# A change to a kernel

A Trainium2 kernel in raw Bass. Each change is traced through the code before it is run; then its result is given, and at the end why.

## The inputs

From the reference program:

~~~python
kernel_name = 'mk_decoder_postln_d1_seqx_r2_bb03a1'
~~~

The reference program's inputs, by name, type and shape:

~~~text
x: float32 [4, 1024, 512]
ctx_1024: float32 [4, 1024, 512]
mask_Bx1xSxS2_ik1: int32 [4, 1, 1024, 1024]
L0_attn_Wq: float32 [512, 512]
L0_attn_bq: float32 [512]
L0_attn_Wk: float32 [512, 512]
L0_attn_bk: float32 [512]
L0_attn_Wv: float32 [512, 512]
L0_attn_bv: float32 [512]
L0_attn_Wf: float32 [512, 512]
L0_attn_bf: float32 [512]
L0_ffn_w_gate: float32 [1536, 512]
L0_ffn_w_up: float32 [1536, 512]
L0_ffn_w_down: float32 [512, 1536]
~~~

## The kernel

This version passes the check below. Parts that the changes do not touch are left out, as marked.

~~~python
from contextlib import ExitStack
import numpy as np
import concourse.bass as bass
from concourse import mybir
F32 = mybir.dt.float32
F16 = mybir.dt.float16
BF16 = mybir.dt.bfloat16
I32 = mybir.dt.int32
I16 = mybir.dt.int16
U16 = mybir.dt.uint16
ALU = mybir.AluOpType
ACT = mybir.ActivationFunctionType
# ... lines 13 to 15 left out
P = 128
B, S, D = 4, 1024, 512
H, HD = 16, 32
# ... lines 19 to 22 left out
ST = S // P
GT = 512
NG = T // GT
TG = GT // P
VW = 2 * HD + 1
# ... lines 28 to 35 left out
class Kit:
# ... lines 37 to 43 left out
    def sb(self, name, shape, dt):
        return self.ctx.enter_context(self.nc.sbuf_tensor(name, shape, dt))
    def ps(self, name, shape, dt=F32):
        return self.ctx.enter_context(self.nc.psum_tensor(name, shape, dt))
# ... lines 48 to 69 left out
class Turner:
    def __init__(self, kit, name, c):
        self.bank = [kit.ps(f"{name}_t{i}", [P, GT]) for i in range(2)]
# ... lines 73 to 94 left out
def preparation_phase(nc, c, x, Wq, bq, Wk, bk, Wv, bv, qk_dram, v_dram, context, k2_dram, v2_dram,
# ... lines 96 to 99 left out
    with ExitStack() as ctx:
        kit = Kit(nc, ctx)
        sb, sem = kit.sb, kit.sem
# ... lines 103 to 112 left out
        v65 = sb("v65", [P, H, 2 * TG, VW], F16)
        cs = [sb(f"cs{v}", [P, TG, D], F32) for v in range(2)]
        ch, cl = sb("ch", [P, KT, GT], F16), sb("cl", [P, KT, GT], F16)
        u65 = sb("u65", [P, H, 2 * TG, VW], F16)
# ... lines 117 to 120 left out
        nk = sb("nk_tiles", [P, ST, TG, P], F16)
# ... lines 122 to 129 left out
        acc = [kit.ps(f"qkv_acc{i}", [P, GT]) for i in range(4)]
        mask_t = kit.ps("mask_t", [P, ST, P], F16)
        w_t = kit.ps("g_t", [P, KT, P])
# ... lines 133 to 143 left out
        spread = lambda t: t[:].unsqueeze(2).to_broadcast([P, NB, 32])
# ... lines 145 to 152 left out
        with nc.Block() as block:
            @block.sync
            def _(sp):
                def load_mask(t, j):
                    sp.dma_start(m32[j], mask[ds(t % (B * ST) * P, P), :]).then_inc(m_in[j], 16)
# ... lines 158 to 180 left out
                with sp.Fori(0, NG // 2) as i:
                    for v in range(2):
# ... lines 183 to 185 left out
                        for e in ORDER:
# ... lines 187 to 214 left out
                            if kind == "w" and weight_tile(v, n) is not None:
# ... lines 216 to 238 left out
            def _(pe):
# ... lines 240 to 242 left out
                with pe.Fori(0, NG // 2) as i:
                    for v in range(2):
                        g = i * 2 + v
                        pe.wait_ge(tr.lo_done, x_bank(g - 1, KT) + 2)
                        for e in ORDER:
                            kind, n = e[0], int(e[1:])
                            if kind == "o":
# ... lines 250 to 252 left out
                                if n < 8:
                                    m, j = slice(n % 4 * P, n % 4 * P + P), n // 4
                                    terms = [(a[:, k, m], b[:, k, :]) for k in range(KT)
                                             for a, b in ((wh[j], xh[v]), (wh[j], xl[v]), (wl[j], xh[v]))]
                                else:
                                    t = slice((n - 8) * P, (n - 8) * P + P)
# ... lines 259 to 267 left out
                            if kind == "m":
                                pe.wait_ge(m_made, (g * TG + n) * 2 + 2)
                                pe.wait_ge(m_copied, g * TG + n)
                                for k in range(ST):
                                    mm = nc.tensor.transpose(mask_t[:, k, :], nq[n][:, k * P:(k + 1) * P], c["idh"][:])
                                mm.then_inc(m_turned, 1)
                            if kind == "w" and weight_tile(v, n) is not None:
# ... lines 275 to 281 left out
            def _(act):
# ... lines 283 to 294 left out
                with act.Fori(0, NG // 2) as i:
                    for v in range(2):
                        g = i * 2 + v
                        for e in ORDER:
                            kind, n = e[0], int(e[1:])
                            if kind == "o" and n < 8:
                                act.wait_ge(summed, g * NO + n + 1)
                                act.wait_ge(l_done, g * NO + max(n + 1, 4))
                                nc.scalar.activation(y32[:, n % 4], acc[n % 4][:], ACT.Identity, scale=1.0 / WSCALE,
# ... lines 304 to 320 left out
                            if kind == "w" and weight_tile(v, n) is not None:
# ... lines 322 to 326 left out
            def _(dve):
# ... lines 328 to 330 left out
                def split_projection(j):
                    src = w32[j]
                    dve.wait_ge(w_in[j], 16 * KT)
                    nc.vector.tensor_scalar(src[:], src[:], WSCALE, None, ALU.mult).then_inc(one, 1)
# ... lines 335 to 343 left out
                def quantise(i, k):
# ... lines 345 to 349 left out
                    nc.vector.tensor_scalar(wscale[:], wscale[:], 1.0 / 7.0, 1e-12, ALU.mult, ALU.max).then_inc(g_steps, 1)
# ... lines 351 to 353 left out
                    nc.vector.tensor_tensor(blocks(wr), blocks(w[k % NW]), spread(winv), ALU.mult).then_inc(g_steps, 1)
# ... lines 355 to 357 left out
                    nc.vector.tensor_tensor(blocks(wq[k % NW]), blocks(wr), spread(wscale), ALU.mult).then_inc(g_quant, 1)
                def mask_inputs(g, v, n):
# ... lines 360 to 364 left out
                    nc.vector.tensor_scalar(mb[n], m32[n], 0.0, -BIG * BIG, ALU.is_equal, ALU.mult).then_inc(m_made, 1)
                    nc.vector.tensor_scalar(nq[n], m32[n], 0.0, -BIG, ALU.is_equal, ALU.mult).then_inc(m_made, 1)
# ... lines 367 to 374 left out
                with dve.Fori(0, NG // 2) as i:
                    for v in range(2):
                        g = i * 2 + v
                        for e in ORDER:
                            kind, n = e[0], int(e[1:])
                            if kind == "o":
                                for a in AHEAD.get(n, "").split():
                                    if a[0] == "m":
                                        mask_inputs(g, v, int(a[1:]))
                                    elif weight_tile(v, int(a[1:])) is not None:
# ... lines 385 to 390 left out
                                else:
# ... lines 392 to 396 left out
                                    nc.vector.scalar_tensor_tensor(out=y32[:, tt], in0=acc[n % 4][:], scalar=1.0 / WSCALE, in1=bvb[:],
                                                                   op0=ALU.mult, op1=ALU.add).then_inc(y_done, 1)
                                    dve.wait_ge(y_done, g * NO + n + 5)
                                    if v == 0:
                                        dve.wait_ge(v_out, i * 16)
                                    nc.vector.tensor_copy(v65[:, :, v * TG + tt, 0:HD], by_head(y32[:, tt])).then_inc(h_done, 1)
                            if kind == "c":
                                tr.lo(nc, dve, ctx_bank(g, n), n, ch, cl)
                            if kind == "x":
                                tr.lo(nc, dve, x_bank(g, n), n, xh[1 - v], xl[1 - v])
                            if kind == "w" and weight_tile(v, n) is not None:
                                k = weight_tile(v, n)
                                dve.wait_ge(g_hi, i * WT + k + 1)
                                nc.vector.scalar_tensor_tensor(out=gl[k % NW], in0=w_t[:], scalar=FSCALE, in1=gh[k % NW],
                                                               op0=ALU.mult, op1=ALU.subtract).then_inc(g_lo, 1)
            @block.gpsimd
            def _(pool):
                pool.wait_ge(b_in, 16 * 10)
                nc.gpsimd.partition_broadcast(bvb[:], bvr[:]).then_inc(b_all, 1)
                with pool.Fori(0, NG // 2) as i:
                    for v in range(2):
                        g = i * 2 + v
                        for e in ORDER:
                            kind, n = e[0], int(e[1:])
                            if kind == "o":
                                pool.wait_ge(h_done, g * NO + n + 1)
                                if n < 8:
                                    nc.gpsimd.tensor_tensor(qk[:, n // 4, 1, n % 4], y32[:, n % 4], qk[:, n // 4, 0, n % 4],
                                                            ALU.subtract).then_inc(l_done, 1)
                                else:
                                    tt = n - 8
                                    nc.gpsimd.tensor_tensor(v65[:, :, v * TG + tt, HD + 1:VW], by_head(y32[:, tt]),
                                                            v65[:, :, v * TG + tt, 0:HD], ALU.subtract).then_inc(l_done, 1)
                            if kind == "u":
                                pool.wait_ge(uh_done, g * TG + n + 1)
                                nc.gpsimd.tensor_tensor(u65[:, :, v * TG + n, HD + 1:VW], by_head(cs[v][:, n]),
                                                        u65[:, :, v * TG + n, 0:HD], ALU.subtract).then_inc(ul_done, 1)
NQK = 4
UH = ST
INPUT = tuple(range(ST))
BIG_FIRST = (7, 0, 6, 1, 5, 2, 4, 3), (0, 7, 1, 6, 2, 5, 3, 4)
SCALE = 2
HB = 4
NI = B * H // HB
TURN = 4
PRIME = 3 * UH
PAIR = 2
def attention_phase(nc, c, name, causal, q_dram, k_dram, v_dram, out_dram, mb_dram=None, nm_dram=None, place_dram=None, kept=None, spare=None):
    with ExitStack() as ctx:
        kit = Kit(nc, ctx)
        SLEAD, ELEAD, NPP = 19, 6, 4
        NPR = PAIR * NPP
        PW = PAIR * S
        sem = lambda n: kit.sem(f"{name}_{n}")
        sb = lambda n, s, d: kit.sb(f"{name}_{n}", s, d)
        qa = [sb(f"qa{j}", [P, S], F16) for j in range(NQK)]
        ka = [sb(f"ka{j}", [P, S], F16) for j in range(NQK)]
        kx = [sb(f"kx{j}", [2 * HD, GT], F16) for j in range(0 if causal else NQK)]
        vh = [sb(f"vh{j}", [P, ST, VW], F16) for j in range(NQK)]
        p32 = [sb(f"p32_{j}", [P, PW], F32) for j in range(NPP)]
        plo = [sb(f"plo{j}", [P, PW], F16) for j in range(NPP)]
        junk = [sb(f"junk{j}", [P, S], BF16) for j in range(2)]
        qmax = [sb(f"qmax{j}", [P, ST], F32) for j in range(2)]
        mrow = [sb(f"mrow{j}", [ST, P], F16) for j in range(NQK)]
        oraw = [sb(f"oraw{j}", [P, ST, HD + 1], F32) for j in range(2)]
        osum = [sb(f"osum{j}", [P, ST, HD], F32) for j in range(2)]
        rden = [sb(f"rden{j}", [P, ST], F32) for j in range(2)]
        ost = sb("ost", [P, ST, HB * HD], F32)
        sc = [kit.ps(f"{name}_sc{j}", [P, S]) for j in range(2)]
        stp = [kit.ps(f"{name}_st{j}", [P, GT]) for j in range(2)]
        ob = [kit.ps(f"{name}_o{j}", [P, ST // 2, VW]) for j in range(2)]
        qk_in = [sem(f"qk_in{j}") for j in range(NQK)]
        mrow_in = [sem(f"mrow_in{j}") for j in range(NQK)]
        v_in = [sem(f"v_in{j}") for j in range(NQK)]
        scored, taken = sem("scored"), sem("taken")
        row_made = sem("row_made")
        chunked = sem("chunked")
        expd = sem("expd")
        lo_v, lo_g = sem("lo_v"), sem("lo_g")
        pv_done = sem("pv_done")
        o_read = sem("o_read")
        o_recip, o_half, o_scaled = sem("o_recip"), sem("o_half"), sem("o_scaled")
        o_out = sem("o_out")
        ready = sem("ready")
        stood = sem("stood")
        if causal:
            kc = sb("kc", [P, ST], F32)
            slopes = sb("slopes", [P, H], F32)
            ramp = [sb(f"ramp{j}", [P, S], F32) for j in range(2)]
            tri = [sb(f"tri{j}", [P, P], F16) for j in range(2)]
            SW = S + ST
            place = sb("place", [H, S], F16)
            at_q, own, slope = sb("at_q", [H, S], F32), sb("own", [P, H], F32), sb("slope", [P, 1], F32)
            placed, place_out, place_in = sem("placed"), sem("place_out"), [sem(f"place_in{j}") for j in range(NQK)]
            strips = sb("strips", [P, H, SW], F32)
            strip = [sb(f"strip{j}", [P, SW], F32) for j in range(NQK)]
            made, strip_made, strip_in = sem("made"), sem("strip_made"), [sem(f"strip_in{j}") for j in range(NQK)]
        else:
            mb = [spare[:, j * (S // 2):(j + 1) * (S // 2)].bitcast(BF16) for j in range(ST)]
            nm = [spare[:, (ST + j) * (S // 2):(ST + j + 1) * (S // 2)].bitcast(F16) for j in range(ST)]
            mb_in, nm_in = [sem(f"mb_in{j}") for j in range(ST)], [sem(f"nm_in{j}") for j in range(ST)]
        def key_range(n, qt):
            if not causal:
                return 0, S
            return (0, (qt + 1) * P) if n % 2 == 0 else (qt * P, S)
        def query_range(n, kt):
            if not causal:
                return 0, S
            return (kt * P, S) if n % 2 == 0 else (0, (kt + 1) * P)
        def rows_of(u):
            n, k = divmod(u, UH)
            return n, k, (BIG_FIRST[n % 2] if causal else INPUT)[k]
        def keys_of(u):
            n, k = divmod(u, UH)
            return n, k, (BIG_FIRST[1 - n % 2] if causal else INPUT)[k]
        def chunks(n, kt):
            a, b = query_range(n, kt)
            return [(max(a, x), min(b, x + GT)) for x in range(0, S, GT) if x < b and x + GT > a]
        def chunks_before(u):
            return 1 + sum(len(chunks(m // UH, keys_of(m)[2])) for m in range(u)) + u // UH + (u % UH >= TURN)
        def chunks_by(u):
            return chunks_before(u) + len(chunks(u // UH, keys_of(u)[2]))
        def turn_before(u):
            return chunks_before(u) - 1
        QKS = 96 if causal else 112
        CS = chunks_before(HB * UH) - 1
        KR = 3 * HD + (2 if causal else 1)
        def steps(eng, prologue, step):
            prologue()
            for t in range(HB * UH):
                step(0, t, False)
            with eng.Fori(1, NI - 1) as i:
                for t in range(HB * UH):
                    step(i, t, False)
            for t in range(HB * UH):
                step(NI - 1, t, True)
        def to_finish(i, t, late):
            n, k = divmod(t, UH)
            return n - 1 if k == late and (n > 0 or not isinstance(i, int) or i > 0) else None
        def on_vector(u):
            return not causal and u % UH == 4
# ... lines 538 to 546 left out
        def lows_of(u):
            j, b = spot(u)
            if on_vector(u) or not causal and u % PAIR == 0 and not on_vector(u + 1):
                return None
            if not causal and u % PAIR == 1 and not on_vector(u - 1):
                return j, 0, b + width(u)
            return j, b, b + width(u)
        def lows_by(u, vector):
            if vector:
                return sum(on_vector(m) for m in range(u + 1))
            return sum(lows_of(m) is not None for m in range(u + 1)) + (lows_of(u) is None)
        LV, LG = lows_by(HB * UH - 1, True), sum(lows_of(m) is not None for m in range(HB * UH))
        def within(last, u):
            return not last or u < HB * UH
        with nc.Block() as block:
            @block.sync
            def _(sp):
                def load_head(i, n):
# ... lines 565 to 569 left out
                    if not causal:
# ... lines 571 to 573 left out
                def load_max(i, n):
                    sp.wait_ge(row_made, i * HB + n + 1)
                    sp.dma_start(qa[n % NQK][3 * HD:3 * HD + 1, :].rearrange("o (a c) -> o a c", a=ST),
# ... lines 577 to 583 left out
                def store(i):
                    sp.wait_ge(o_scaled, i * HB + HB + 1)
                    columns = ds(i % (H // HB) * (HB * HD), HB * HD)
                    if causal:
                        out = out_dram[ds(i // (H // HB) * S, S), columns].rearrange("(t p) n -> p t n", p=P)
                    else:
                        out = kept[:, ds(i // (H // HB) * ST, ST), columns]
                    sp.dma_start(out, ost[:]).then_inc(o_out, 16)
                def load_mb(b, qt):
                    sp.dma_start(mb[qt], mb_dram[ds(b * S + qt * P, P), :]).then_inc(mb_in[qt], 16)
                def load_nm(b, kt):
                    sp.dma_start(nm[kt], nm_dram.rearrange("b k q -> (b k) q")[ds(b * S + kt * P, P), :]).then_inc(nm_in[kt], 16)
                def step(i, t, last, next_batch=None, first=False):
                    n, k = divmod(t, UH)
                    if t == SCALE + 2 and not first:
# ... lines 599 to 604 left out
                    if k == UH - 1:
                        sp.wait_ge(chunked, i * CS + chunks_by((n + 1) * UH - 1))
                        load_head(i, n + NQK)
                        if causal:
# ... lines 609 to 611 left out
                    if next_batch is not None:
# ... lines 613 to 625 left out
                for n in range(NQK):
# ... lines 627 to 629 left out
                    if n == 0 and not causal:
                        for q in range(UH):
                            load_mb(0, q)
                if not causal:
                    for q in range(UH):
                        load_nm(0, q)
                if causal:
# ... lines 637 to 640 left out
                if causal:
# ... lines 642 to 648 left out
                if causal:
# ... lines 650 to 656 left out
                for t in range(HB * UH):
                    step(NB - 1, t, False, None if causal else 1)
                with sp.Fori(1, B - 1) as b:
# ... lines 660 to 662 left out
                    for t in range(HB * UH):
                        step(b * NB + (NB - 1), t, False, None if causal else b + 1)
                with sp.Fori(NI - NB, NI - 1) as i:
                    for t in range(HB * UH):
                        step(i, t, False)
                for t in range(HB * UH):
                    step(NI - 1, t, True)
                store(NI - 1)
                sp.wait_ge(o_out, 16 * NI)
                for j in range(NQK):
                    sp.wait_ge(qk_in[j], QKS * (NI + 1))
                    sp.wait_ge(v_in[j], 16 * (NI + 1 if j < NQK - 1 else NI))
                    if causal:
                        sp.wait_ge(strip_in[j], 16 * (NI + 1))
                        sp.wait_ge(place_in[j], 16 * (NI + 1))
            @block.tensor
            def _(pe):
                def scores(i, u):
                    n, at, qt = rows_of(u)
# ... lines 682 to 685 left out
                    if not causal:
                        nc.tensor.matmul(sc[slot % 2][:, 0:GT], qa[j][0:HD, qt * P:(qt + 1) * P], ka[j][0:HD, 0:GT], start=True, stop=True)
                        nc.tensor.matmul(sc[slot % 2][:, GT:S], qa[j][HD:2 * HD, qt * P:(qt + 1) * P], kx[j][HD:2 * HD, :],
                                         start=True, stop=True).then_inc(scored, 1)
                        return
                    k0, k1 = key_range(n, qt)
                    for k in range(k0, k1, GT):
                        w = min(GT, k1 - k)
                        mm = nc.tensor.matmul(sc[slot % 2][:, k - k0:k - k0 + w], qa[j][0:3 * HD, qt * P:(qt + 1) * P],
                                              ka[j][0:3 * HD, k:k + w], start=True, stop=True)
                    mm.then_inc(scored, 1)
                def turn_max(i, n, cc, last=False):
                    pe.wait_ge(taken, i * (HB * UH) + (min(n + 1, HB) if last else n + 1) * UH + 2)
                    pe.wait_ge(expd, i * CS + cc + 1)
                    nc.tensor.transpose(stp[cc % 2][0:ST, 0:P], qmax[n % 2][:], c["idf"][:]).then_inc(chunked, 1)
# ... lines 701 to 706 left out
                def key_scores(i, u):
                    n, at, kt = keys_of(u)
                    j = n % NQK
                    if at == 0:
                        pe.wait_ge(mrow_in[j], (i + n // NQK + 1) * 16)
                        if causal:
                            pe.wait_ge(place_in[j], (i + n // NQK + 1) * 16)
                    if not causal and n % HB == 0:
                        pe.wait_ge(nm_in[kt], (i + n // HB) // (H // HB) * 16 + 16)
                    cc = chunks_before(u)
                    for q0, q1 in chunks(n, kt):
# ... lines 718 to 720 left out
                        diag = causal and q0 <= kt * P < q1
                        mm = nc.tensor.matmul(out[:, 0:w], lhs, qa[j][0:KR, q0:q1], start=True, stop=causal)
# ... lines 723 to 725 left out
                        if not causal:
# ... lines 727 to 729 left out
                def values(i, u):
                    n, at, kt = keys_of(u)
                    if at == 0:
                        pe.wait_ge(v_in[n % NQK], i * 16 + 16)
                        pe.wait_ge(o_read, (i * HB + n) * 2 + 2)
# ... lines 735 to 738 left out
                        pe.wait_ge(lo_g, i * LG + lows_by(u, False))
                    a, z = query_range(n, kt)
                    j, b = spot(u)
                    high, rest = high_of(u), plo[j][:, b:b + width(u)]
                    for qt in range(a // P, z // P):
                        q = slice(qt * P - a, qt * P - a + P)
                        out = ob[qt // 4]
                        first = at == 0 and qt % 4 == 0
                        last_kt = at == max(keys_of(n * UH + k)[1] for k in range(UH)
                                            if query_range(n, keys_of(n * UH + k)[2])[0] <= qt * P < query_range(n, keys_of(n * UH + k)[2])[1])
                        nc.tensor.matmul(out[:, qt % 4, :], high[:, q], vh[n % NQK][:, kt, :], start=first, stop=False, skip_group_check=True)
                        mm = nc.tensor.matmul(out[:, qt % 4, 0:HD + 1], rest[:, q], vh[n % NQK][:, kt, 0:HD + 1],
                                              start=False, stop=last_kt, skip_group_check=True)
                    mm.then_inc(pv_done, 1)
                    return mm
                if causal:
                    pe.wait_ge(made, 10 + H)
                pe.wait_ge(ready, NQK)
                def prologue():
                    for u in range(SLEAD):
                        ahead(0, u, False)
                        if u == UH + 1:
                            turn_max(0, 0, 0)
                    for u in range(ELEAD):
                        late_max(0, u, False)
                        key_scores(0, u)
                def step(i, t, last):
                    ahead(i, t + SLEAD, last)
                    late_max(i, t + ELEAD, last)
                    if within(last, t + ELEAD):
                        key_scores(i, t + ELEAD)
                    values(i, t)
                steps(pe, prologue, step)
            @block.scalar
            def _(act):
                act.sem_inc(expd, 2)
                def exps(i, u):
                    n, at, kt = keys_of(u)
                    act.wait_ge(pv_done, i * (HB * UH) + u - NPR + 1 + PRIME)
                    if causal and at == 0:
                        act.wait_ge(strip_in[n % NQK], (i + n // NQK + 1) * 16)
                    cc = chunks_before(u)
                    a, z = query_range(n, kt)
                    j, b = spot(u)
                    for q0, q1 in chunks(n, kt):
                        act.wait_ge(chunked, i * CS + cc + 1)
                        bias = strip[n % NQK][:, S + kt:S + kt + 1] if causal else 0.0
                        nc.scalar.activation(p32[j][:, b + q0 - a:b + q1 - a], stp[cc % 2][:, 0:q1 - q0], ACT.Exp,
                                             bias=bias, scale=SM).then_inc(expd, 1)
                        cc += 1
                def max_row(i, n, cc):
                    act.wait_ge(chunked, i * CS + cc + 1)
                    act.wait_ge(mrow_in[n % NQK], (i + n // NQK) * 16)
                    nc.scalar.mul(mrow[n % NQK][:], stp[cc % 2][0:ST, 0:P], -1.0 / BIG).then_inc(expd, 1)
                    act.wait_ge(expd, i * CS + cc + 3)
                    act.sem_inc(row_made, 1)
                def late_max(i, u, last):
                    if u % UH == TURN and within(last, u):
                        max_row(i, u // UH + 1, turn_before(u))
                def prologue():
                    max_row(0, 0, 0)
                    for u in range(ELEAD):
                        late_max(0, u, False)
                        exps(0, u)
                def step(i, t, last):
                    late_max(i, t + ELEAD, last)
                    if within(last, t + ELEAD):
                        exps(i, t + ELEAD)
                    if t % UH == UH - 1:
                        n = t // UH
                        head = i * HB + n
                        act.wait_ge(pv_done, i * (HB * UH) + t + 1 + PRIME)
                        act.wait_ge(o_scaled, head)
                        for j in range(2):
                            nc.scalar.copy(oraw[n % 2][:, 4 * j:4 * j + 4, :], ob[j][:, :, 0:HD + 1]).then_inc(o_half, 1)
                steps(act, prologue, step)
            @block.vector
            def _(dve):
                dve.sem_inc(taken, 2)
                dve.sem_inc(pv_done, PRIME)
                dve.sem_inc(o_scaled, 1)
                dve.sem_inc(o_read, 2)
                for j in range(NQK):
                    nc.vector.memset(ka[j][3 * HD:KR, :], BIG).then_inc(ready, 1)
                if causal:
                    dve.wait_ge(made, 10 + H)
                    for n in range(H):
                        nc.vector.tensor_scalar(strips[:, n, S:SW], kc[:], slopes[:, n:n + 1], SM, ALU.mult, ALU.mult).then_inc(ready, 1)
                    nc.vector.tensor_tensor(own[:], slopes[:], c["idf"][:, 0:H], ALU.mult).then_inc(placed, 1)
                    dve.wait_ge(placed, 1)
                    nc.vector.tensor_reduce(slope[:], own[:], AX.X, ALU.add).then_inc(placed, 1)
                    dve.wait_ge(placed, 2)
                    nc.vector.tensor_scalar(place[:], at_q[:], slope[0:H, :], -1.0 / BIG, ALU.mult, ALU.mult).then_inc(placed, 1)
                def maxima(i, u):
                    n, at, qt = rows_of(u)
                    slot = u
                    k0, k1 = key_range(n, qt)
                    w = k1 - k0
                    done = i * (HB * UH) + slot
                    dve.wait_ge(scored, done + 1)
                    dve.wait_ge(taken, done + 1)
                    if at == 0 and (n > 1 or not isinstance(i, int) or i > 0):
                        dve.wait_ge(row_made, i * HB + n - 1)
                    if causal:
                        if at == 0:
                            dve.wait_ge(strip_in[n % NQK], (i + n // NQK + 1) * 16)
                        bias = strip[n % NQK][:, S - w:S] if n % 2 == 0 else strip[n % NQK][:, 0:w]
                    else:
                        if n % HB == 0:
                            dve.wait_ge(mb_in[qt], (i + n // HB) // (H // HB) * 16 + 16)
                        bias = mb[qt]
                    dve.sem_inc(stood, 1)
                    nc.vector.tensor_tensor_reduce(junk[slot % 2][:, 0:w], sc[slot % 2][:, 0:w], bias, 1.0, -3e38,
                                                   ALU.add, ALU.max, qmax[n % 2][:, qt:qt + 1]).then_inc(taken, 1)
                def ahead(i, u, last):
                    if within(last, u):
                        maxima(i, u)
                def low(i, u):
                    n, at, kt = keys_of(u)
                    if not on_vector(u):
                        return
                    dve.wait_ge(expd, i * CS + chunks_by(u) + 2)
                    j, b = spot(u)
                    q = slice(b, b + width(u))
                    nc.vector.tensor_tensor(plo[j][:, q], p32[j][:, q], high_of(u), ALU.subtract).then_inc(lo_v, 1)
                def gather(i, n):
                    head = i * HB + n
                    dve.wait_ge(o_scaled, head)
                    for j in range(2):
                        qs = slice(4 * j, 4 * j + 4)
                        dve.wait_ge(o_half, head * 2 + j + 1)
                        nc.vector.tensor_tensor(osum[n % 2][:, qs, :], ob[j][:, :, HD + 1:VW], oraw[n % 2][:, qs, 0:HD],
                                                ALU.add).then_inc(o_read, 1)
                def scale(i, n):
                    head, m = i * HB + n, n % HB
                    nc.vector.reciprocal(rden[n % 2][:], oraw[n % 2][:, :, HD]).then_inc(o_recip, 1)
                    dve.wait_ge(o_recip, head + 1)
                    dve.wait_ge(o_read, head * 2 + 4)
                    if m == 0:
                        dve.wait_ge(o_out, i * 16)
                    nc.vector.tensor_tensor(ost[:, :, m * HD:(m + 1) * HD], osum[n % 2][:],
                                            rden[n % 2][:].unsqueeze(2).to_broadcast([P, ST, HD]), ALU.mult).then_inc(o_scaled, 1)
                def prologue():
                    for u in range(SLEAD):
                        ahead(0, u, False)
                def step(i, t, last):
                    n = to_finish(i, t, 0)
                    if n is not None:
                        gather(i, n)
                    ahead(i, t + SLEAD, last)
                    if within(last, t + ELEAD - 3):
                        low(i, t + ELEAD - 3)
                    n = to_finish(i, t, SCALE)
                    if n is not None:
                        scale(i, n)
                steps(dve, prologue, step)
                gather(NI - 1, HB - 1)
                scale(NI - 1, HB - 1)
            @block.gpsimd
            def _(pool):
                if causal:
                    nc.gpsimd.iota(kc[:], pattern=[[P, ST]], base=-S // 2, channel_multiplier=1, allow_small_or_imprecise_dtypes=True).then_inc(made, 1)
                    nc.gpsimd.iota(at_q[:], pattern=[[1, S]], base=-S // 2, channel_multiplier=0, allow_small_or_imprecise_dtypes=True).then_inc(made, 1)
                    for n in range(H):
                        s = 24.0 ** (-(n // 2 + 1) / (H // 2)) / SM
                        nc.gpsimd.memset(slopes[:, n:n + 1], s if n % 2 == 0 else -s).then_inc(made, 1)
                    for j in range(2):
                        nc.gpsimd.memset(tri[j][:], 0.0).then_inc(made, 1)
                        nc.gpsimd.iota(ramp[j][:], pattern=[[1, S]], base=(P - S, 0)[j], channel_multiplier=-1,
                                       allow_small_or_imprecise_dtypes=True).then_inc(made, 1)
                    pool.wait_ge(made, 6 + H)
                    for j, sign in enumerate((-1, 1)):
                        nc.gpsimd.affine_select(out=ramp[j][:], in_=ramp[j][:], compare_op=ALU.is_ge, fill=sign * 4.5e9,
                                                base=sign * (P - S, 0)[j], pattern=[[sign, S]], channel_multiplier=-sign).then_inc(made, 1)
                        nc.gpsimd.affine_select(out=tri[j][:], in_=tri[j][:], compare_op=ALU.is_ge, fill=-BIG,
                                                base=0, pattern=[[-sign, P]], channel_multiplier=sign).then_inc(made, 1)
                    pool.wait_ge(made, 10 + H)
                def low(i, u):
                    if lows_of(u) is None:
                        return
                    pool.wait_ge(expd, i * CS + chunks_by(u) + 2)
                    j, a, z = lows_of(u)
                    high = p32[j][:, a:z].bitcast(BF16).rearrange("p (q h) -> p q h", h=2)[:, :, 1]
                    nc.gpsimd.tensor_tensor(plo[j][:, a:z], p32[j][:, a:z], high, ALU.subtract).then_inc(lo_g, 1)
                def prologue():
                    if causal:
                        for n in range(H):
                            nc.gpsimd.tensor_scalar(strips[:, n, 0:S], ramp[n % 2][:], slopes[:, n:n + 1], 1.0, ALU.mult, ALU.mult).then_inc(strip_made, 1)
                    for u in range(ELEAD - 1):
                        low(0, u)
                def step(i, t, last):
                    if within(last, t + ELEAD - 1):
                        low(i, t + ELEAD - 1)
                steps(pool, prologue, step)
class Norm:
    def __init__(self, kit, name):
        self.st = [kit.sb(f"{name}_bn{j}", [P, 6], F32) for j in range(2)]
        self.mv = [kit.sb(f"{name}_mv{j}", [P, 2], F32) for j in range(2)]
        self.sd = [kit.sb(f"{name}_sd{j}", [P, 1], F32) for j in range(2)]
        self.rs = [kit.sb(f"{name}_rs{j}", [P, 1], F32) for j in range(2)]
        self.steps = kit.sem(f"{name}_steps")
        self.root = kit.sem(f"{name}_root")
        self.recip = kit.sem(f"{name}_recip")
        self.stood = kit.sem(f"{name}_stood")
    def statistics(self, nc, dve, n, j, r):
        nc.vector.bn_stats(self.st[j][:], r).then_inc(self.steps, 1)
        dve.wait_ge(self.steps, n * 3 + 1)
        dve.sem_inc(self.stood, 1)
        nc.vector.bn_aggr(self.mv[j][:], self.st[j][:]).then_inc(self.steps, 1)
        dve.wait_ge(self.steps, n * 3 + 2)
        nc.vector.tensor_scalar(self.mv[j][:, 1:2], self.mv[j][:, 1:2], EPS, None, ALU.add).then_inc(self.steps, 1)
    def square_root(self, nc, act, n, j):
        act.wait_ge(self.steps, n * 3 + 3)
        nc.scalar.activation(self.sd[j][:], self.mv[j][:, 1:2], ACT.Sqrt).then_inc(self.root, 1)
    def scale(self, nc, dve, n, j, out, r):
        dve.wait_ge(self.root, n + 1)
        nc.vector.reciprocal(self.rs[j][:], self.sd[j][:]).then_inc(self.recip, 1)
        dve.wait_ge(self.recip, n + 1)
        return nc.vector.tensor_scalar(out, r, self.mv[j][:, 0:1], self.rs[j][:, 0:1], ALU.subtract, ALU.mult)
def projection_phase(nc, c, attn, x, Wf, bf, x1_dram, q_dram):
    NT, NS, LATE = NG * TG, 3, 2
    with ExitStack() as ctx:
        kit = Kit(nc, ctx)
# ... lines 962 to 974 left out
        acc = [kit.ps(f"proj_acc{j}", [P, D]) for j in range(NS)]
        xt = [kit.ps(f"x1_t{j}", [P, KT, P]) for j in range(2)]
# ... lines 977 to 986 left out
        with nc.Block() as block:
# ... lines 988 to 1029 left out
            def _(pe):
# ... lines 1031 to 1042 left out
                for n in range(NT):
# ... lines 1044 to 1050 left out
                    t = slice(tt * P, (tt + 1) * P)
# ... lines 1052 to 1060 left out
            def _(act):
# ... lines 1062 to 1069 left out
                def normalise(n):
# ... lines 1071 to 1074 left out
                    nc.scalar.activation(x1[v][:, tt, :], res[n % NS][:], ACT.Identity, scale=rs[n % NS][:, 0:1],
# ... lines 1076 to 1088 left out
            def _(dve):
# ... lines 1090 to 1094 left out
                nc.vector.tensor_scalar(wh[:], w32[:], WSCALE, None, ALU.mult).then_inc(wsplit, 1)
                dve.wait_ge(wsplit, 1)
                nc.vector.scalar_tensor_tensor(out=wl[:].rearrange("p k n -> p (k n)"), in0=w32[:].rearrange("p k n -> p (k n)"), scalar=WSCALE,
                                               in1=wh[:].rearrange("p k n -> p (k n)"), op0=ALU.mult, op1=ALU.subtract).then_inc(wsplit, 1)
# ... lines 1099 to 1103 left out
                for n in range(NT):
# ... lines 1105 to 1110 left out
                    nc.vector.scalar_tensor_tensor(out=res[j][:], in0=acc[j][:], scalar=1.0 / WSCALE, in1=xs[v][:, tt, :],
                                                   op0=ALU.mult, op1=ALU.add).then_inc(added, 1)
# ... lines 1113 to 1122 left out
                    nc.vector.scalar_tensor_tensor(out=nm[j][:], in0=mv[j][:, 0:1], scalar=-1.0, in1=rs[j][:],
                                                   op0=ALU.mult, op1=ALU.mult).then_inc(centred, 1)
# ... lines 1125 to 1130 left out
def second_norm_phase(nc, x1_dram, x2, xmax, loads):
    TQ, NR, NS = 2, 5, 3
    NQ = T // (TQ * P)
    with ExitStack() as ctx:
        kit = Kit(nc, ctx)
# ... lines 1136 to 1141 left out
        added, stats, aggregated, root, recip, centred, scaled, maxed, done, stood, eps_set = (kit.sem(f"s_{n}") for n in (
            "added", "stats", "aggregated", "root", "recip", "centred", "scaled", "maxed", "done", "stood", "eps_set"))
        weights_in = kit.sem("s_weights")
        rows = lambda n: x2[:, n * D:(n + 1) * D]
        with nc.Block() as block:
# ... lines 1147 to 1162 left out
            def _(act):
                act.wait_ge(eps_set, 1)
                for g in range(NQ):
# ... lines 1166 to 1169 left out
                    for tt in range(TQ):
                        nc.scalar.activation(rows(g * TQ + tt), rows(g * TQ + tt), ACT.Identity, scale=rs[j][:, tt:tt + 1],
                                             bias=nm[j][:, tt:tt + 1]).then_inc(scaled, 1)
            @block.vector
            def _(dve):
                nc.vector.memset(eps[:], EPS).then_inc(eps_set, 1)
                def statistics(g):
                    j = g % NS
                    if g >= NS:
                        dve.wait_ge(scaled, (g - NS) * TQ + TQ)
# ... lines 1180 to 1186 left out
                def scale(g):
# ... lines 1188 to 1191 left out
                    nc.vector.scalar_tensor_tensor(out=nm[j][:], in0=mv[j][:, :, 0], scalar=-1.0, in1=rs[j][:],
                                                   op0=ALU.mult, op1=ALU.mult).then_inc(centred, 1)
                def largest(g):
                    dve.wait_ge(scaled, g * TQ + TQ)
                    nc.vector.tensor_reduce(tmax[:, g:g + 1], x2[:, g * (TQ * D):(g + 1) * (TQ * D)], AX.X, ALU.max,
                                            apply_absolute_value=True).then_inc(maxed, 1)
                for g in range(NQ):
# ... lines 1199 to 1201 left out
                    scale(g)
# ... lines 1203 to 1206 left out
def quantisers(nc, c, name, of):
    with ExitStack() as ctx:
        kit = Kit(nc, ctx)
        wide = [kit.sb(f"{name}_wide{j}", [P, P], F32) for j in range(len(of))]
        amax = [kit.sb(f"{name}_amax{j}", [P, 1], F32) for j in range(len(of))]
        turned = [kit.ps(f"{name}_t{j}", [P, P]) for j in range(len(of))]
        spread, across, reduced, steps, in_units = (kit.sem(f"{name}_{n}") for n in ("spread", "across", "reduced", "steps", "in_units"))
        with nc.Block() as block:
# ... lines 1215 to 1220 left out
            def _(dve):
                for j, (pmax, scale, inverse, unit) in enumerate(of):
                    nc.vector.tensor_copy(wide[j][:], pmax[:].to_broadcast([P, P])).then_inc(spread, 1)
                for j, (pmax, scale, inverse, unit) in enumerate(of):
# ... lines 1225 to 1227 left out
                    if unit is not None:
                        nc.vector.tensor_scalar(amax[j][:], amax[j][:], unit[:, 0:1], None, ALU.mult).then_inc(in_units, 1)
                        dve.wait_ge(in_units, 1)
                    nc.vector.tensor_scalar(scale[:], amax[j][:], 1.0 / QMAX, 1e-12, ALU.mult, ALU.max).then_inc(steps, 1)
                    dve.wait_ge(steps, 2 * j + 1)
                    nc.vector.reciprocal(inverse[:], scale[:]).then_inc(steps, 1)
                    dve.wait_ge(steps, 2 * j + 2)
                    if unit is not None:
                        nc.vector.tensor_scalar(inverse[:], inverse[:], unit[:, 0:1], None, ALU.mult).then_inc(in_units, 1)
                        dve.wait_ge(in_units, 2)
def gate_phase(nc, c, x2, spare, x2_dram, scale, inverse, wts, y_dram, x_dram, gmax, loads):
    NY = 3
    with ExitStack() as ctx:
        kit = Kit(nc, ctx)
# ... lines 1242 to 1248 left out
        acc = [kit.ps(f"gt_acc{j}", [P, GT]) for j in range(4)]
        weights_in = kit.sem("gt_weights")
        scaled, added, rounded = kit.sem("gt_scaled"), kit.sem("gt_added"), kit.sem("gt_rounded")
# ... lines 1252 to 1257 left out
        with nc.Block() as block:
# ... lines 1259 to 1293 left out
            def _(act):
                for d in range(KT):
                    tr.hi(nc, act, d, d, xh[0])
                act.wait_ge(scaled, 1)
                with act.Fori(0, NG // 2) as i:
                    for v in range(2):
                        g = i * 2 + v
                        for o in range(FT):
# ... lines 1302 to 1304 left out
                            nc.scalar.activation(y[o % NY][:], acc[o % 4][:], ACT.Copy, scale=yscale[:, 0:1]).then_inc(out_done, 1)
# ... lines 1306 to 1315 left out
            def _(dve):
                tr.prime(dve)
                dve.sem_inc(maxed, NY)
                nc.vector.tensor_scalar(yscale[:], scale[:], 1.0 / FSCALE, None, ALU.mult).then_inc(scaled, 1)
                def quantise(g):
                    nc.vector.tensor_scalar(xq[:].rearrange("p t n -> p (t n)"), x2[:, ds(g % NG * (TG * D), TG * D)], inverse[:, 0:1], MAGIC,
                                            ALU.mult, ALU.add).then_inc(added, 1)
# ... lines 1323 to 1339 left out
                nc.vector.tensor_reduce(gmax[:], tmax[:], AX.X, ALU.max).then_inc(scaled, 1)
                dve.wait_ge(scaled, 2)
def up_phase(nc, x_dram, scale, wts, gate_dram, sg, isg, hunit, y_dram, res, h_dram, ymax, hmax):
    NT, NR, NY, NW, LATE = NG * FT, 4, 3, 7, 3
    TOP = MAGIC + 65535.0
    with ExitStack() as ctx:
        kit = Kit(nc, ctx)
# ... lines 1347 to 1353 left out
        acc = [kit.ps(f"v_acc{j}", [P, GT]) for j in range(4)]
# ... lines 1355 to 1367 left out
        with nc.Block() as block:
# ... lines 1369 to 1417 left out
            def _(act):
                def front(n):
# ... lines 1420 to 1422 left out
                    nc.scalar.activation(ra[n % NR][:], wk[n % NW][:], ACT.Identity, scale=isg[:, 0:1], bias=magic[:, 0:1]).then_inc(added, 1)
                def sigmoid(n):
                    act.wait_ge(added, n + 1)
                    nc.scalar.activation(wk[n % NW][:], low_half(ra[n % NR][:], I16), ACT.Sigmoid, scale=sg[:, 0:1]).then_inc(sig, 1)
                def evict(n):
                    act.wait_ge(summed, n + 1)
                    m = spilled(n)
                    if m is not None and m >= NY:
# ... lines 1431 to 1433 left out
                    nc.scalar.activation(up_tile(n), acc[n % 4][:], ACT.Copy, scale=yscale[:, 0:1]).then_inc(evicted, 1)
# ... lines 1435 to 1442 left out
            def _(pool):
                def units(n):
                    pool.wait_ge(sig, n + 1)
                    nc.gpsimd.tensor_scalar(wk[n % NW][:], wk[n % NW][:], 65536.0, MAGIC, ALU.mult, ALU.add).then_inc(inc, 1)
# ... lines 1447 to 1455 left out
            def _(dve):
                nc.vector.memset(magic[:], MAGIC).then_inc(ready, 1)
                nc.vector.tensor_scalar(yscale[:], scale[:], 1.0 / FSCALE, None, ALU.mult).then_inc(ready, 1)
                nc.vector.tensor_scalar(hunit[:], sg[:], 1.0 / 65536.0, None, ALU.mult).then_inc(ready, 1)
                def product(n):
                    dve.wait_ge(clipped, n + 1)
                    nc.vector.scalar_tensor_tensor(out=wk[n % NW][:], in0=wk[n % NW][:], scalar=-MAGIC, in1=low_half(ra[n % NR][:], I16),
                                                   op0=ALU.add, op1=ALU.mult).then_inc(prod, 1)
# ... lines 1464 to 1483 left out
def product_phase(nc, h_dram, y_dram, res, ish, isu, o_dram, omax):
# ... lines 1485 to 1493 left out
    with ExitStack() as ctx:
        kit = Kit(nc, ctx)
# ... lines 1496 to 1511 left out
        with nc.Block() as block:
            @block.sync
            def _(sp):
                def load(n):
# ... lines 1516 to 1520 left out
                    if m is not None:
# ... lines 1522 to 1526 left out
                for n in range(NT):
# ... lines 1528 to 1531 left out
                    if m is not None:
# ... lines 1533 to 1538 left out
            def _(act):
                act.wait_ge(ready, 1)
                for n in range(NT):
                    act.wait_ge(h_in[n % NH], 16 * (n // NH + 1))
                    nc.scalar.activation(h[n % NH][:], h[n % NH][:], ACT.Identity, scale=ish[:, 0:1], bias=magic[:, 0:1]).then_inc(added, 1)
                    m = spilled(n)
                    if m is not None:
                        act.wait_ge(u_in[m % NU], 16 * (m // NU + 1))
                    nc.scalar.activation(up_tile(n), up_tile(n), ACT.Identity, scale=isu[:, 0:1], bias=magic[:, 0:1]).then_inc(added, 1)
            @block.vector
            def _(dve):
# ... lines 1550 to 1553 left out
                for n in range(NT):
                    dve.wait_ge(added, 2 * n + 2)
                    m = spilled(n)
                    if m is not None and m >= NO:
                        dve.wait_ge(stored[m % NO], 16 * (m // NO))
                    nc.vector.tensor_tensor(out_tile(n), low_half(h[n % NH][:], I16), low_half(up_tile(n), I16), ALU.mult).then_inc(prod, 1)
# ... lines 1560 to 1565 left out
def product_quantiser(nc, c, omax, sh, su, so, iso):
    with ExitStack() as ctx:
        kit = Kit(nc, ctx)
        wide, turned = kit.sb("qo_wide", [P, P], F32), kit.ps("qo_t", [P, P])
        amax, unit, inv = (kit.sb(f"qo_{n}", [P, 1], F32) for n in ("amax", "unit", "inv"))
        spread, across, reduced, steps = (kit.sem(f"qo_{n}") for n in ("spread", "across", "reduced", "steps"))
        with nc.Block() as block:
# ... lines 1573 to 1577 left out
            def _(dve):
                nc.vector.tensor_copy(wide[:], omax[:].to_broadcast([P, P])).then_inc(spread, 1)
                nc.vector.tensor_tensor(unit[:], sh[:], su[:], ALU.mult).then_inc(steps, 1)
# ... lines 1581 to 1584 left out
                nc.vector.tensor_tensor(amax[:], amax[:], unit[:], ALU.mult).then_inc(steps, 1)
                dve.wait_ge(steps, 2)
                nc.vector.tensor_scalar(so[:], amax[:], 1.0 / QMAX, 1e-12, ALU.mult, ALU.max).then_inc(steps, 1)
# ... lines 1588 to 1590 left out
                nc.vector.tensor_tensor(iso[:], inv[:], unit[:], ALU.mult).then_inc(steps, 1)
                dve.wait_ge(steps, 5)
def down_phase(nc, o_dram, res, so, iso, wd, x2_dram, out):
    with ExitStack() as ctx:
        kit = Kit(nc, ctx)
# ... lines 1596 to 1602 left out
        acc = [kit.ps(f"d_acc{j}", [P, D]) for j in range(2)]
# ... lines 1604 to 1609 left out
        with nc.Block() as block:
# ... lines 1611 to 1637 left out
            def _(pe):
                with pe.Fori(0, NG // 2) as i:
                    for v in range(2):
                        g = i * 2 + v
                        for tt in range(TG):
                            pe.wait_ge(added, g * TG + tt + 1)
                            t = slice(tt * P, (tt + 1) * P)
# ... lines 1645 to 1653 left out
            def _(act):
                act.wait_ge(ready, 2)
                def round_row(g, v, f):
                    row = res[:, ds(g % NG * GT + f * T, GT)] if f < RES else o32[v][:, f - RES]
                    nc.scalar.activation(row, row, ACT.Identity, scale=iso[:, 0:1], bias=magic[:, 0:1]).then_inc(rounded, 1)
# ... lines 1659 to 1670 left out
            def _(dve):
                dve.sem_inc(added, 2)
                nc.vector.memset(magic[:], MAGIC).then_inc(ready, 1)
                nc.vector.tensor_scalar(ysc[:], so[:], 1.0 / FSCALE, None, ALU.mult).then_inc(ready, 1)
# ... lines 1675 to 1684 left out
                with dve.Fori(0, NG // 2) as i:
                    for v in range(2):
                        g = i * 2 + v
                        dve.wait_ge(summed, g * TG)
                        for tt in range(TG):
# ... lines 1690 to 1695 left out
                            nc.vector.scalar_tensor_tensor(out=rs[j][:], in0=acc[j][:], scalar=ysc[:, 0:1], in1=xt[j][:],
                                                           op0=ALU.mult, op1=ALU.add).then_inc(added, 1)
                            dve.wait_ge(added, n + 3)
                            norm.statistics(nc, dve, n, j, rs[j][:])
                            norm.scale(nc, dve, n, j, rs[j][:], rs[j][:]).then_inc(normed, 1)
def feed_forward(nc, c, res, x1_dram, w_dram, scratch, out):
# ... lines 1702 to 1704 left out
    with ExitStack() as ctx:
        kit = Kit(nc, ctx)
        names = ("x", "gate", "up", "h", "o")
        pmax, scale, inverse = ({n: kit.sb(f"{k}_{n}", [P, 1], F32) for n in names} for k in ("pmax", "scale", "inverse"))
        hunit = kit.sb("hunit", [P, 1], F32)
        of = lambda n, unit=None: (pmax[n], scale[n], inverse[n], unit)
        wd = [kit.sb(f"wd_{n}", [P, FT, D], F16) for n in ("hi", "lo")]
        x2 = res[:, 0:T // P * D]
        with ExitStack() as up_scope:
            wu = [Kit(nc, up_scope).sb(f"wu_{n}", [P, FT, KT, P], F16) for n in ("hi", "lo")]
            with ExitStack() as gate_scope:
# ... lines 1716 to 1722 left out
                gate_phase(nc, c, x2, res[:, T // P * D:], x2_dram, scale["x"], inverse["x"], wg, gate_dram, x_dram, pmax["gate"], tiles(wu, 1) + down_tiles)
            quantisers(nc, c, "qg", [of("gate")])
            up_phase(nc, x_dram, scale["x"], wu, gate_dram, scale["gate"], inverse["gate"], hunit, up_dram, res, h_dram,
# ... lines 1726 to 1728 left out
        product_quantiser(nc, c, pmax["o"], scale["h"], scale["up"], scale["o"], inverse["o"])
        down_phase(nc, o_dram, res, scale["o"], inverse["o"], wd, x2_dram, out)
def decoder_layer(nc, x, context, mask, Wq, bq, Wk, bk, Wv, bv, Wf, bf, w_gate, w_up, w_down, out):
# ... lines 1732 to 1740 left out
    v_dram, v2_dram = scratch("scr_v", [B * H, P, ST, VW], F16), scratch("scr_v2", [B * H, P, ST, VW], F16)
# ... lines 1742 to 1770 left out
~~~

## The check

Each version is built for the chip and then run in the instruction-level simulator with its race detector on. The run must end, and the outputs must be finite and agree with the reference within bounds. A version can fail by a data race, a semaphore race, a deadlock, NaN or inf, wrong values, a read of memory that it has not written, or a refusal by the build. The simulator fills memory that was never written with NaN and refuses most reads of bytes that still belong to an earlier tile. The race detector takes semaphore waits and drains, with what follows from them, as order. Queue order serves between TensorE's matmuls and transposes, except in the row-tile case below; on another engine it does not order a compute instruction's write after an earlier compute instruction's read, whatever the distance. It also counts as data races, when nothing orders them, two engines on one PSUM bank and 32-partition quadrant, reads included; two matmuls from different row tiles of one tiling mode into one bank and quadrant; and two Pool instructions in which different Q7 cores both read or both write the same 16 partitions, the cores being counted from each operand's start partition. A wait on an engine's compute instruction covers its earlier compute instructions. Most reads of SBUF or PSUM bytes last written under another tensor's name are refused, padding included.

## Change 1, to the kernel above

~~~diff
--- before.py
+++ after.py
@@ -459,12 +459,13 @@
         qmax = [sb(f"qmax{j}", [P, ST], F32) for j in range(2)]
         mrow = [sb(f"mrow{j}", [ST, P], F16) for j in range(NQK)]
         oraw = [sb(f"oraw{j}", [P, ST, HD + 1], F32) for j in range(2)]
-        osum = [sb(f"osum{j}", [P, ST, HD], F32) for j in range(2)]
         rden = [sb(f"rden{j}", [P, ST], F32) for j in range(2)]
         ost = sb("ost", [P, ST, HB * HD], F32)
         sc = [kit.ps(f"{name}_sc{j}", [P, S]) for j in range(2)]
         stp = [kit.ps(f"{name}_st{j}", [P, GT]) for j in range(2)]
-        ob = [kit.ps(f"{name}_o{j}", [P, ST // 2, VW]) for j in range(2)]
+        whole = [kit.ps(f"{name}_o{j}", [P, GT]) for j in range(2)]
+        ob = [t[:, 0:ST // 2 * VW].rearrange("p (t w) -> p t w", w=VW) for t in whole]
+        osum = [t[:, GT - ST // 2 * HD:].rearrange("p (t w) -> p t w", w=HD) for t in whole]
         qk_in = [sem(f"qk_in{j}") for j in range(NQK)]
         mrow_in = [sem(f"mrow_in{j}") for j in range(NQK)]
         v_in = [sem(f"v_in{j}") for j in range(NQK)]
@@ -867,7 +868,7 @@
                     for j in range(2):
                         qs = slice(4 * j, 4 * j + 4)
                         dve.wait_ge(o_half, head * 2 + j + 1)
-                        nc.vector.tensor_tensor(osum[n % 2][:, qs, :], ob[j][:, :, HD + 1:VW], oraw[n % 2][:, qs, 0:HD],
+                        nc.vector.tensor_tensor(osum[j], ob[j][:, :, HD + 1:VW], oraw[n % 2][:, qs, 0:HD],
                                                 ALU.add).then_inc(o_read, 1)
                 def scale(i, n):
                     head, m = i * HB + n, n % HB
@@ -876,8 +877,11 @@
                     dve.wait_ge(o_read, head * 2 + 4)
                     if m == 0:
                         dve.wait_ge(o_out, i * 16)
-                    nc.vector.tensor_tensor(ost[:, :, m * HD:(m + 1) * HD], osum[n % 2][:],
-                                            rden[n % 2][:].unsqueeze(2).to_broadcast([P, ST, HD]), ALU.mult).then_inc(o_scaled, 1)
+                    for j in range(2):
+                        qs = slice(4 * j, 4 * j + 4)
+                        scaled = nc.vector.tensor_tensor(ost[:, qs, m * HD:(m + 1) * HD], osum[j],
+                                                         rden[n % 2][:, qs].unsqueeze(2).to_broadcast([P, ST // 2, HD]), ALU.mult)
+                    scaled.then_inc(o_scaled, 1)
                 def prologue():
                     for u in range(SLEAD):
                         ahead(0, u, False)
~~~

### Trace

1. The hunks, in order.
- Allocation: the two SBUF tensors `osum{j}` go. `ob` had PSUM tensors of shape [P, 4, 65]. There are now two PSUM tensors `whole[j]` of [P, 512] fp32. `ob[j]` is a view of columns 0 to 259, and `osum[j]` is a view of columns 384 to 511.
- `gather`: the sum's output is `osum[j]`, indexed by half j and no longer by head parity.
- `scale`: one multiply becomes two, each reading `osum[j]` and `rden[n % 2][:, qs]` and writing `ost[:, qs, ...]`. Only the second increments `o_scaled`.

2. Does PSUM hold it? `sc` is 2 × 4096 bytes, `stp` is 2 × 2048 and `whole` is 2 × 2048. That makes 8192 + 4096 + 4096 = 16384 bytes, which is all 8 banks. The preparation phase's printed tensors also come to 8 banks (two in `Turner`, four `acc`, `mask_t`, `w_t`), so no PSUM tensor is held across phases. It fits.

3. Shapes and overlap. 4 × 65 = 260 and 512 − 4 × 32 = 384, so the views are disjoint: `ob` takes bytes 0 to 1039 and `osum` bytes 1536 to 2047. Both lie in the one 2 KiB bank of `whole[j]`. `osum[j]` is [P, 4, 32], which matches `ob[j][:, :, HD + 1:VW]`, and the broadcast of `rden[:, qs]` is [P, 4, 32] too. The shapes agree.

4. Operands. `gather` reads PSUM (`ob`) and SBUF (`oraw`) and writes fp32 to PSUM. `scale` reads PSUM (`osum`) and SBUF (`rden`). The Trainium skill's PSUM page allows a VectorE instruction one PSUM tensor input and 4-byte writes, so both are legal. `osum` is written under the name `whole[j]` by `gather` before `scale` reads it, with `dve.wait_ge(o_read, head * 2 + 4)` between them: 2 initial plus two per head reaches 2·head + 4 after both halves. The read finds written data.

5. Does a later matmul destroy `osum`? `start=first` at `at == 0 and qt % 4 == 0` clears the accumulation bits of the whole bank, but not its data. The matmul outputs stay in columns 0 to 259. The values survive that clearing; whether the accesses are ordered is a separate matter.

6. Which engine may use the banks while `scale` reads them? Formerly the last access to the `ob` banks for a head was `gather`, whose `o_read` releases TensorE: `pe.wait_ge(o_read, (i * HB + n) * 2 + 2)`. For head 1 this is 4, reached after head 0's gather. Now `scale` reads the same two banks afterwards and announces itself only through `o_scaled`, which no printed TensorE wait tests. The question is whether another chain orders them.

7. Run it around head 0 and head 1, with i = 0 and non-causal. On VectorE, step t = 8 does `gather(0, 0)`, then maxima 27 and `low(13)`, which does nothing because 13 % 8 is not 4. Step 9 does maxima 28 and `low(12)`+1 by the formula t + 3.

8. That index needs correction: `low` is called with t + ELEAD − 3 = t + 3, so step 8 calls `low(11)` and step 9 calls `low(12)`, the one on VectorE. Step 10 does maxima 29, then `low(13)`, which does nothing, then `scale(0, 0)` since 10 % 8 = SCALE.

9. On TensorE, step t issues the work of `ahead(t + 19)`, then `key_scores(t + 6)`, then `values(t)`. Step 10 thus scores slot 29, then runs `values(10)`. Maxima 29 waits `scored >= 30`, so `scale(0)` is after scores 29, and after `values(8)` and `values(9)`, which come earlier in TensorE's order. Those two are safe.

10. What of `values(10)`? It follows scores 29 in TensorE's queue, so `scored` says nothing of it. It has at = 2, so the `o_read` wait does not apply. Its inputs come from `expd` and `lo_g` for u = 10; the low part is made by GpSimd, and none of it depends on VectorE's `scale(0)`. Even the VectorE low parts do not help: `values(12)` needs `low(12)`, done in VectorE step 9, before `scale`.

11. The score slots are the other route back. `sc[slot % 2]` is refilled only after `taken` of the slot two before; the first lines of `scores` are left out, but a reuse of two slots needs no more than that. Scores 29 in step 10 needs maxima 27, and scores 31 in step 12 needs maxima 29, which VectorE issues before `scale(0)`. Scores 32 in step 13 needs maxima 30, issued after `scale(0)`, and a wait on it covers the earlier instructions. The printed waits therefore leave `values(10)`, `values(11)` and `values(12)` free to run beside `scale(0)`. `turn_max`'s printed wait on `taken` for n = 2 is (2 + 1) × 8 + 2 = 26, which is earlier still.

12. Those calls are non-causal with query range 0 to 1024, so `values(10)` writes qt 0 to 7, hence both `ob` banks on all 128 partitions, while `scale(0)` reads both. The Trainium skill's PSUM page says that a TensorE write and a VectorE read on one bank and quadrant collide even at disjoint columns, and asks for ordering by bank and quadrant. The columns being separate does not close this.

13. A middle head has the same offsets: TensorE step 8n + 2 runs `values(8n + 2)` against VectorE's `scale(n − 1)`. The causal instance has the same step positions. At the end, `scale(NI - 1, HB - 1)` follows the final gather with no more values, so only the last head is free of it.

14. Is the lost parity buffer a second fault? `gather(1)` rewrites `osum[j]` after `scale(0)` read it. It waits `o_half`, which ScalarE gives after `pv_done` of `values(15)`; TensorE reaches that after scores 32, thus after maxima 30 and `scale(0)`. This chain orders the pair. ScalarE's `oraw` copies from those banks fall behind the same chain.

15. The unmarked first multiply of `scale` writes `ost` in half 0; the increment on the second covers it, and the store waits `o_scaled`. That is sound.

16. Ranking: no refusal, unwritten read or deadlock follows from the printed lines, as no wait was added or removed. The conflict between `scale`'s PSUM reads and the next head's `values` matmuls recurs at each head but the last and lacks any order. The forecast is a data race on the PSUM banks of `whole[0]` and `whole[1]`.

Verdict before the run: it fails with a data race (chance of passing: 4 in 100).

### Result

The version failed with a data race.

~~~text
PsumBankConflict: PSUM bank conflict (core 0): DVE READ(self_o0) and the earlier PE WRITE(self_o0) both use PSUM bank 6, partitions 0-31, and nothing orders them: the earlier instruction is PE instruction #2027 and engine DVE is only synchronized with PE instructions through #2002.
Prior Instruction I-3858 :  PE Matmult out=[dt.float32@self_o0_set+65:[[512, 128], [1, 33]]] in=[dt.float16@self_vh1_set+65:[[520, 128], [1, 33]], dt.float16@self_plo1_set+1152:[[2048, 128], [1, 128]]] start_tensor_calc=False stop_tensor_calc=False tile_size=(128, 128) tile_position=(0, 0)  update:S[self_pv_done]++1
Current Instruction I-6476 : DVE TensorTensor wait:S[self_o_out]>=0 out=[dt.float32@self_ost_set:[[1024, 128], [128, 4], [1, 32]]] in=[dt.float32@self_o0_set+384:[[512, 128], [1, 128]], dt.float32@self_rden0_set:[[8, 128], [1, 4], [0, 32]]] op=AluOpType.mult 
~~~

## Trying a fix

Steps 6 to 12 found this fault: in `self_o0`, PSUM bank 6, partitions 0-31, the DVE TensorTensor is `scale`'s read at +384, and PE instruction #2027 is a `values` matmul, while DVE is synchronized with PE only through #2002. TensorE needs a wait on `o_scaled`, with `scale` moved ahead of the maxima that would otherwise deadlock it.

~~~diff
--- before.py
+++ after.py
@@ -733,5 +733,5 @@
                     if at == 0:
                         pe.wait_ge(v_in[n % NQK], i * 16 + 16)
-                        pe.wait_ge(o_read, (i * HB + n) * 2 + 2)
+                        pe.wait_ge(o_scaled, i * HB + n + 1)
                     pe.wait_ge(expd, i * CS + chunks_by(u) + 2)
                     if on_vector(u):
@@ -890,10 +890,8 @@
                     if n is not None:
                         gather(i, n)
+                        scale(i, n)
                     ahead(i, t + SLEAD, last)
                     if within(last, t + ELEAD - 3):
                         low(i, t + ELEAD - 3)
-                    n = to_finish(i, t, SCALE)
-                    if n is not None:
-                        scale(i, n)
                 steps(dve, prologue, step)
                 gather(NI - 1, HB - 1)
~~~

One initial increment plus one per scaled head makes `i * HB + n + 1` mean that the previous head is scaled, its gather included. `scale` now needs no score after the matmuls it releases, so no cycle shows. The chain through `pv_done` and `o_half` orders the next gather. The remaining risk is the earlier `o_out` wait: the store likely sits at SyncE step `SCALE + 2`, before step 8, behind left-out waits. That risk looks small. Chance of passing: 88 in 100.

The patched version passed the check.

The run confirms the repair in the simulator, not on a chip: at each head's first key tile TensorE now waits for the previous head's `scale`, and this cures the fault with `osum` still in PSUM. The order added is the one the shared bank needs. It gives up the overlap of `scale` with the next head's `values`. The store's place at step `SCALE + 2` was a guess at left-out lines, and the move of `scale` was not tested alone.

## Why change 1 failed

The deciding rule, in the check and on the Trainium skill's PSUM page, goes by bank and 32-partition quadrant, whatever the columns. Before the change `gather` was VectorE's last access to the `ob` banks for a head, and the `o_read` it gives let TensorE in again. The change put `scale`'s two reads of those banks after that signal. On a chip the harm comes when the two overlap in time: the page measures the collision error and mostly wrong reads.

The trace in hindsight. The forecast was right. Steps 6 and 9 to 12 decided it: their window, `values(10)` to `values(12)` beside `scale(0)`, holds the reported call.

Step 7 is false at "`low(13)`, which does nothing": VectorE step 8 calls `low(11)`, from 8 + 6 − 3. Its "`low(12)`+1 by the formula" is also wrong: step 9 calls `low(12)`. Step 8 corrected both.

Steps 7 and 12 worked the non-causal case. The reported pair is causal: a call whose last matmul is for qt 1 has query range 0 to 256, so kt is 1, which `BIG_FIRST[0]` puts at position 3 of head 1. It is `values(11)`, and it writes only `whole[0]`. Step 13 had extended the positions to the causal instance. No run showed whether the non-causal instance trips too.

Step 11 rested on left-out `scores` lines; the missing order in the message bears out its window for `values(11)`. Step 14's chain rested on them too, and its no to a second fault does not hold for every head. In the last pass VectorE's last `maxima` is in step 12, since `within` stops `t + SLEAD` at 31. No later `taken` can then carry `scale(i, 1)` of step 18 to TensorE before `gather(i, 2)` of step 24 rewrites `osum[j]`. The other printed waits do not carry it either: `o_scaled` is tested there only for the head before, and `low(20)` is in step 17. No printed line of change 1 orders that write after that read, or ScalarE's `oraw` copies of head 2 after it; the run stopped at the first fault and tested neither. In the patched version that pair is ordered by printed lines alone: `o_scaled`, then `values`, `pv_done` and `o_half`.

To carry over. When a scratch buffer moves into spare columns of a matmul's PSUM bank, check that the semaphore which lets TensorE back into that bank comes after the last read of the scratch, since disjoint columns of one bank and quadrant still collide.
